# A change to a kernel

A Trainium2 kernel in raw Bass. Each change is traced through the code before it is run; then its result is given, and at the end why.

## The inputs

The reference program's inputs, by name, type and shape:

~~~text
L0_attn_x: float32 [4, 1024, 128]
L0_attn_ema_out: float32 [128]
L0_attn_logit_decay: float32 []
L0_attn_log_tau: float32 []
L0_attn_log_blend: float32 []
L0_attn_logit_blend_seq: float32 []
L0_ffn_router_W: float32 [128, 8]
L0_ffn_router_b: float32 [8]
L0_ffn_W1: float32 [8, 128, 512]
L0_ffn_b1: float32 [8, 512]
L0_ffn_W2: float32 [8, 512, 128]
L0_ffn_b2: float32 [8, 128]
L0_c: float32 [4, 128]
L0_wmod: float32 [128, 768]
~~~

## The kernel

This version passes the check below. Parts that the changes do not touch are left out, as marked.

~~~python
import concourse.bass as bass
from concourse import mybir
from contextlib import ExitStack
f32, bf16, i32 = mybir.dt.float32, mybir.dt.bfloat16, mybir.dt.int32
ALU = mybir.AluOpType
ACT = mybir.ActivationFunctionType
AX = mybir.AxisListType
B, T, D = 4, 1024, 128
P = 128
NT = T // P
H = NT // 2
HALVES = 2 * B
GROUPS = [((2 * b, 2 * b + 1), 2 * b + 3) for b in range(B - 1)] + [((HALVES - 2,), HALVES), ((HALVES - 1,), HALVES + 1)]
RING = 6
E, F = 8, 512
FC = F // P
TOKENS = B * T
TILES = (TOKENS + E * (P - 1)) // P
REGION = TOKENS + P
DUMMY = TILES - TOKENS // P
H2, X1, GG, TOK = 0, D, 2 * D, 3 * D
ROW = 3 * D + 4
LN_EPS = 1e-5
GELU_A = 0.044715
GELU_C = 0.7978845608028654
MASKED = -4.0
SLOTS = 6
WINDOWS, WINDOW = TILES // SLOTS + 1, SLOTS + 2
SA, CA, GA, SB, CB, GB = range(6)
MOD_PARTS = ((0, 2), (2, 6))
WARM = 10
CONSTS = 13
def wait_for(eng, sem, value):
    if not (isinstance(value, int) and value <= 0):
        eng.wait_ge(sem, value)
def build(nc, x_d, ema_d, decay_d, tau_d, blend_d, seq_d, rw_d, rb_d, w1_d, b1_d, w2_d, b2_d, c_d, wmod_d, out_d):
    ctx = ExitStack()
    with ctx:
        def sb(name, shape, dt=f32):
            return ctx.enter_context(nc.sbuf_tensor(name, shape, dt))
        def sem(name):
            return ctx.enter_context(nc.semaphore(name))
        rows_d = nc.dram_tensor("expert_rows", [E * REGION + DUMMY * P, ROW], f32, kind="Internal").ap()
# ... lines 44 to 48 left out
        ones_h = sb("ones_h", [P, P], bf16)
# ... lines 50 to 52 left out
        exp_base = sb("exp_base", [P, NT, E])
        row128 = sb("row128", [1, E, TOKENS // P])
        upto = sb("upto", [1, E, E])
        tile_no = sb("tile_no", [1, WINDOWS * WINDOW])
        tok_no = sb("tok_no", [P, B * NT], i32)
        pad_row = sb("pad_row", [P, ROW])
        w1 = sb("w1", [P, E * F])
# ... lines 60 to 96 left out
        on = sb("on", [P, NT, D])
# ... lines 98 to 117 left out
        top = sb("top", [P, NT])
# ... lines 119 to 122 left out
        hot_sum = sb("hot_sum", [P, E], bf16)
# ... lines 124 to 127 left out
        cnt = sb("cnt", [1, E])
        cmp1 = sb("cmp1", [1, E, TOKENS // P])
        ntile = sb("ntile", [1, E])
        cum = sb("cum", [1, E, E])
        tend = sb("tend", [1, E])
        past = sb("past", [1, WINDOWS * WINDOW, E])
        past_n = sb("past_n", [1, WINDOWS * WINDOW, E])
        ek = sb("ek", [1, WINDOWS * WINDOW])
        skipped = sb("skipped", [1, WINDOWS * WINDOW])
        rk = sb("rk", [1, WINDOWS * WINDOW])
        rk2 = sb("rk2", [1, WINDOWS * WINDOW])
        tile_exp = sb("tile_exp", [1, WINDOWS * WINDOW], i32)
        tile_row = sb("tile_row", [1, WINDOWS * WINDOW], i32)
        pad_at = sb("pad_at", [1, E], i32)
        tb = [sb(f"tb{s}", [P, ROW]) for s in range(SLOTS)]
        ob = [sb(f"ob{s}", [P, D]) for s in range(SLOTS)]
        tok = [sb(f"tok{s}", [P, 1], i32) for s in range(SLOTS)]
# ... lines 145 to 150 left out
        banks = ctx.enter_context(nc.psum_tensor("banks", [P, 8, 512], f32))
# ... lines 152 to 155 left out
        p_ema = banks[:, 6, 0:H]
        p_logit = banks[:, 7, 0:NT * E].rearrange("p (t e) -> p t e", e=E)
        p_rank = banks[:, 7, NT * E:2 * NT * E].rearrange("p (t e) -> p t e", e=E)
        p_count = banks[:, 7, 0:E]
        p_b1 = banks[:, 7, 2 * NT * E:2 * NT * E + E * FC]
        p_h2T = [banks[:, a, 0:P] for a in (0, 1)]
        p_hid = [banks[:, a, :] for a in (2, 3)]
        p_y = [banks[:, a, 0:D] for a in (6, 7)]
        names = """ld_c ld_wmod ld_small ld_ema ld_w1 ld_w2 ld_b ld_b1 dummy_out pads_out b1_T b1_ok
            pool_own consts ema_sq ema_ss ema_cl ema_rn ema_n c_T c_exp c_sil mod_raw mod4_ok mod_ps mod_sb
            scal_e scal_ok dve_prep
            bn1 mv1_d var1_d pw1 nb1 xn1_d hm1_d h1_d sq_d wg_d th_d out2_d og_d ss_d ssc_d pwn on_d
            tr1 onT_d ema_d2 sim_d mx_d mx0_d fam1_d fam_d nov_d gate_d x1_d bn2 mv2_d var2_d pw2 nb2 xn2_d hm2_d h2_d
            tr2 h2T_d rt_d lg_d lmax_d lz_d lexp_d lsum_d top_d cand_d cmin_d hot_d rank_d hotn_d hots_d pl_d pl2_d posf_d pos_d
            gg_d cnt_d tab_own table_d
            t_h2T t_h2s t_w1s t_hid t_hidb t_hidr t_y t_y1 t_y2 t_fin put_turn""".split()
        S = {n: sem(n) for n in names}
        ld_xa = [sem(f"ld_xa{i}") for i in range(2)]
        ld_xr = [sem(f"ld_xr{i}") for i in range(2)]
        rows_out = [sem(f"rows_out{i}") for i in range(RING)]
        loaded = [sem(f"loaded{s}") for s in range(SLOTS)]
        stored = [sem(f"stored{s}") for s in range(SLOTS)]
        block = ctx.enter_context(nc.Block())
        def mod(u, which):
            return mods[:, u // 2, which:which + 1, :].to_broadcast([P, H, D])
        def mods_of(eng, u):
            eng.wait_ge(S["mod_sb"], 2 * (u // 2) + 2)
        def half(buf, u):
            a = H * (u % 2)
# ... lines 185 to 189 left out
        def run_at(u, work):
            if 0 <= u < HALVES:
                work(u)
        def router_at(m, work):
            for g, (units, at) in enumerate(GROUPS):
                if at == m:
                    work(g)
# ... lines 197 to 200 left out
        def tile_at(i, j, d):
            q = 2 + j - d
            return 6 * i + q, q % SLOTS, i + q // SLOTS
        def steps(eng, step, table=None):
            def window(i):
                if table is None:
                    return None
                at = table[0:1, i * WINDOW:i * WINDOW + WINDOW] if isinstance(i, int) else \
                    table[0:1, bass.ds(i * WINDOW, WINDOW)]
                _, values = nc.values_load_multi_w_load_instructions(
                    at, engines=[eng.engine], min_val=0, max_val=E - 1,
                    skip_runtime_bounds_check_because="the table is clamped to the experts on chip")
                return values
            first = window(0)
            for j in range(4, SLOTS):
                step(-1, j, lambda d: first[2 + j - d - SLOTS])
            for j in range(SLOTS):
                step(0, j, lambda d: first[2 + j - d])
            with eng.Fori(1, (TILES - 3) // SLOTS) as i:
                now = window(i)
                for j in range(SLOTS):
                    step(i, j, lambda d: now[2 + j - d])
            last = window((TILES - 3) // SLOTS)
            for j in range(3):
                step((TILES - 3) // SLOTS, j, lambda d: last[2 + j - d])
        def lives(i, j, d):
            n = tile_at(i, j, d)[0]
            return not isinstance(n, int) or 0 <= n < TILES
        @block.sync
        def _(sp):
            sp.dma_start(c4[:, :], c_d).then_inc(S["ld_c"], 16)
            def load_xa(u):
                if u >= 2:
                    sp.wait_ge(S["xn1_d"], u - 1)
                sp.dma_start(half(xa, u), half_x(u)).then_inc(ld_xa[u % 2], 16)
            def load_xr(u):
                if u >= 2:
                    sp.wait_ge(S["x1_d"], u - 1)
                sp.dma_start(half(xr, u), half_x(u)).then_inc(ld_xr[u % 2], 16)
            load_xa(0)
            sp.dma_start(wmod[:, :], wmod_d).then_inc(S["ld_wmod"], 16)
            load_xa(1)
            load_xr(0)
            load_xr(1)
            sp.wait_ge(S["consts"], CONSTS)
            sp.dma_start(rows_d[E * REGION:E * REGION + DUMMY * P, :].rearrange("(j p) c -> p j c", p=P),
                         pad_row[:, :].unsqueeze(1).to_broadcast([P, DUMMY, ROW])).then_inc(S["dummy_out"], 16)
            load_xa(2)
            load_xa(3)
            for u in range(2, HALVES):
                if u + 2 < HALVES:
                    load_xa(u + 2)
                load_xr(u)
            def rows_of(i):
                at = tile_row[0:1, i * WINDOW:i * WINDOW + WINDOW] if isinstance(i, int) else \
                    tile_row[0:1, bass.ds(i * WINDOW, WINDOW)]
                _, values = nc.values_load_multi_w_load_instructions(
                    at, engines=[sp.engine], min_val=0, max_val=E * REGION + (DUMMY - 1) * P,
                    skip_runtime_bounds_check_because="a tile's rows lie in a region whatever the counts are")
                return values
            sp.wait_ge(S["table_d"], 1)
            _, pads = nc.values_load_multi_w_load_instructions(
                pad_at[0:1, :], engines=[sp.engine], min_val=0, max_val=E * REGION - P,
                skip_runtime_bounds_check_because="an expert has at most all tokens")
            for e in range(E):
                sp.dma_start(rows_d[bass.ds(pads[e], P), :], pad_row[:, :]).then_inc(S["pads_out"], 16)
            at = rows_of(0)
            for n, q in enumerate(rows_out):
                sp.wait_ge(q, 16 * H * len(range(n, HALVES, RING)))
            sp.wait_ge(S["pads_out"], 16 * E)
            sp.wait_ge(S["dummy_out"], 16)
            def load(i, slot, at):
                if not isinstance(i, int) or i > 0:
                    sp.wait_ge(S["t_fin"], (i - 1) * SLOTS + slot + 1)
                sp.dma_start(tb[slot][:, :], rows_d[bass.ds(at[slot], P), :]).then_inc(loaded[slot], 16)
            for slot in range(SLOTS):
                load(0, slot, at)
            with sp.Fori(1, TILES // SLOTS) as i:
                at = rows_of(i)
                for slot in range(SLOTS):
                    load(i, slot, at)
            at = rows_of(TILES // SLOTS)
            for slot in range(TILES % SLOTS):
                load(TILES // SLOTS, slot, at)
            for slot in range(SLOTS):
                sp.wait_ge(stored[slot], 16 * ((TILES - 1 - slot) // SLOTS + 1))
        @block.gpsimd
        def _(pool):
            own = [0]
            def chain(ins):
                own[0] += 1
                ins.then_inc(S["pool_own"], 1)
                pool.wait_ge(S["pool_own"], own[0])
            def const(ins):
                ins.then_inc(S["consts"], 1)
            chain(pool.memset(ident[:, :], 0.0))
# ... lines 297 to 322 left out
            const(pool.iota(exp_less8[:, :, :], [[0, NT], [1, E]], **{**big, "base": -E}))
            const(pool.iota(exp_base[:, :, :], [[0, NT], [REGION, E]], **big))
            const(pool.iota(row128[:, :, :], [[0, E], [P, TOKENS // P]], **big))
            const(pool.iota(tile_no[:, :], [[SLOTS, WINDOWS], [1, WINDOW]], **big))
            const(pool.iota(tok_no[:, :], [[P, B * NT]], base=0, channel_multiplier=1))
            def pow_half(out, in_, done):
                pool.tensor_tensor(out, in_, minus_half[:, 0:in_.shape[1]], ALU.pow).then_inc(done, 1)
            def rstd1_of(u):
                pool.wait_ge(S["var1_d"], u + 1)
# ... lines 332 to 382 left out
            last_row = pool.snap(TOKENS - 1)
            def put(i, j, _):
                if not lives(i, j, 2):
                    return
                n, slot, rnd = tile_at(i, j, 2)
                pool.wait_ge(S["t_fin"], n + 1)
                pool.sem_inc(S["put_turn"], 1)
                pool.indirect_dma_start(out_rows, bass.IndirectOffsetOnAxis(ap=tok[slot][:, :], axis=0),
                                        ob[slot][:, :], None, bounds_check=last_row, oob_is_err=False)\
                    .then_inc(stored[slot], 16)
            steps(pool, put)
        @block.scalar
        def _(act):
            act.dma_start(ema[:, 0:1], ema_d.unsqueeze(1)).then_inc(S["ld_ema"], 16)
            act.wait_ge(S["c_T"], 1)
            act.activation(sil[:, 0, :], banks[:, 7, 0:B], ACT.Exp, scale=-1.0).then_inc(S["c_exp"], 1)
            act.dma_start(scal[:, 0:1], tau_d.unsqueeze(0).to_broadcast([P, 1])).then_inc(S["ld_small"], 16)
            act.dma_start(scal[:, 1:2], blend_d.unsqueeze(0).to_broadcast([P, 1])).then_inc(S["ld_small"], 16)
            act.dma_start(scal[:, 2:3], seq_d.unsqueeze(0).to_broadcast([P, 1])).then_inc(S["ld_small"], 16)
            act.dma_start(rw[:, :], rw_d).then_inc(S["ld_small"], 16)
            act.dma_start(b1_rows[:, :], b1_d.rearrange("e (c p) -> (e c) p", p=P)).then_inc(S["ld_b1"], 16)
            act.dma_start(rb[:, :], rb_d.unsqueeze(0).to_broadcast([P, E])).then_inc(S["ld_small"], 16)
            def normed(u, src, out, rstd, nbias, done):
                for t in range(H):
                    at = H * (u % 2) + t
# ... lines 408 to 413 left out
            def normed2(u):
                act.wait_ge(S["nb2"], u + 1)
                wait_for(act, S["hm2_d"], u - 1)
                normed(u, lambda t: rows_ring[u % RING][:, t, X1:X1 + D], xn2, rstd2, nbias2, S["xn2_d"])
# ... lines 418 to 446 left out
            def h2T_out(u):
                act.wait_ge(S["tr2"], u + 1)
                if u >= 2:
                    act.wait_ge(S["rt_d"], group_of(u - 2)[0] + 1)
                a = T // 2 * (u % 2)
                act.activation(h2T[:, a:a + T // 2], p_h2, ACT.Copy).then_inc(S["h2T_d"], 1)
            def router_exp(g):
                act.wait_ge(S["lz_d"], g + 1)
                n = tiles_of(g)
                act.activation(lexp[:, 0:n, :], lz[:, 0:n, :], ACT.Exp).then_inc(S["lexp_d"], 1)
            def row_gates(u):
                g, first = group_of(u)
                act.wait_ge(S["top_d"], g + 1)
                mods_of(act, u)
                src = mods[:, u // 2, GB, :]
                rows = rows_ring[u % RING]
                wait_for(act, rows_out[u % RING], 16 * H * (u // RING))
                for t in range(H):
                    act.activation(rows[:, t, GG:GG + D], src, ACT.Copy, scale=top[:, first + t:first + t + 1])
                toks = tok_no[:, u * H:u * H + H]
                act.activation(rows[:, :, TOK:TOK + 1].bitcast(i32).squeeze(2), toks, ACT.Copy).then_inc(S["gg_d"], 1)
# ... lines 468 to 478 left out
            for m in range(-1, HALVES):
# ... lines 480 to 497 left out
                if m == 0:
                    act.wait_ge(S["b1_T"], 1)
                    act.activation(b1[:, :], p_b1, ACT.Copy).then_inc(S["b1_ok"], 1)
                run_at(m + 1, onT_out)
                run_at(m + 2, square)
# ... lines 503 to 505 left out
                router_at(m, router_exp)
                if m % 2 == 1:
                    run_at(m - 3, row_gates)
            normed2(HALVES - 1)
            router_exp(len(GROUPS) - 2)
            row_gates(HALVES - 3)
            h2T_out(HALVES - 1)
            row_gates(HALVES - 2)
            router_exp(len(GROUPS) - 1)
            row_gates(HALVES - 1)
            act.wait_ge(S["table_d"], 1)
            act.wait_ge(S["ld_w1"], 16)
            def tile_step(i, j, expert):
                if lives(i, j, 0):
                    n, slot, _ = tile_at(i, j, 0)
                    wait_for(act, S["t_hid"], n - 1)
                    act.activation(w1s[slot % 2][:, :], w1[:, bass.ds(expert(0) * F, F)], ACT.Copy).then_inc(S["t_w1s"], 1)
                    act.wait_ge(S["t_h2T"], n + 1)
                    act.activation(h2s[slot % 2][:, :], p_h2T[slot % 2], ACT.Copy).then_inc(S["t_h2s"], 1)
                if lives(i, j, 1):
                    n, slot, _ = tile_at(i, j, 1)
                    act.wait_ge(S["t_hidb"], n + 1)
                    wait_for(act, S["t_y"], n - 1)
                    act.activation(hid[slot % 2][:, :], hidb[slot % 2][:, :], ACT.Relu).then_inc(S["t_hidr"], 1)
            steps(act, tile_step, tile_exp)
        @block.vector
        def _(dve):
            prep = [0]
            def chain(ins):
                prep[0] += 1
                ins.then_inc(S["dve_prep"], 1)
                dve.wait_ge(S["dve_prep"], prep[0])
# ... lines 538 to 587 left out
                dve.tensor_reduce(mx[:, at:at + 1], p_sim[t % 2][:, 0:(at + 1) * P], AX.X, ALU.max).then_inc(S["mx_d"], 1)
# ... lines 589 to 597 left out
                dve.scalar_tensor_tensor(half(fam, u), half(mx, u), w_seq, fam1[:, :], ALU.mult, ALU.add).then_inc(S["fam_d"], 1)
# ... lines 599 to 616 left out
            def bias2(u):
                dve.wait_ge(S["pw2"], u + 1)
                wait_for(dve, S["xn2_d"], u - 1)
                dve.scalar_tensor_tensor(half(nbias2, u), half(mv2, u)[:, :, 0], -1.0, half(rstd2, u), ALU.mult, ALU.mult)\
                   .then_inc(S["nb2"], 1)
            def scale2(u):
                dve.wait_ge(S["xn2_d"], u + 1)
                dve.wait_ge(S["mod_sb"], 2 * (u // 2) + 2)
                wait_for(dve, S["h2_d"], u - 1)
                dve.tensor_tensor(half(hm2, u), half(xn2, u), mod(u, CB), ALU.mult).then_inc(S["hm2_d"], 1)
            def router_a(g):
                n = tiles_of(g)
                dve.wait_ge(S["rt_d"], g + 1)
                dve.tensor_tensor(lg[:, 0:n, :], p_logit[:, 0:n, :], rb[:, :].unsqueeze(1).to_broadcast([P, n, E]), ALU.add)\
                   .then_inc(S["lg_d"], 1)
                dve.wait_ge(S["lg_d"], g + 1)
                dve.tensor_reduce(lmax[:, 0:n], lg[:, 0:n, :], AX.X, ALU.max).then_inc(S["lmax_d"], 1)
                dve.wait_ge(S["lmax_d"], g + 1)
                dve.tensor_tensor(lz[:, 0:n, :], lg[:, 0:n, :], of_value(lmax[:, 0:n], E), ALU.subtract).then_inc(S["lz_d"], 1)
                dve.wait_ge(S["lz_d"], g + 1)
                dve.scalar_tensor_tensor(cand[:, 0:n, :], lz[:, 0:n, :], 0.0, exp_less8[:, 0:n, :], ALU.is_equal, ALU.mult)\
                   .then_inc(S["cand_d"], 1)
                dve.wait_ge(S["cand_d"], g + 1)
                dve.tensor_reduce(cmin[:, 0:n], cand[:, 0:n, :], AX.X, ALU.min).then_inc(S["cmin_d"], 1)
                dve.wait_ge(S["cmin_d"], g + 1)
                dve.tensor_tensor(hot[:, 0:n, :], exp_less8[:, 0:n, :], of_value(cmin[:, 0:n], E), ALU.is_equal).then_inc(S["hot_d"], 1)
            def router_b(g):
                n = tiles_of(g)
                dve.wait_ge(S["lexp_d"], g + 1)
                dve.tensor_reduce(lsum[:, 0:n], lexp[:, 0:n, :], AX.X, ALU.add).then_inc(S["lsum_d"], 1)
                dve.wait_ge(S["lsum_d"], g + 1)
                wait_for(dve, S["gg_d"], GROUPS[g][0][0])
                dve.reciprocal(top[:, 0:n], lsum[:, 0:n]).then_inc(S["top_d"], 1)
# ... lines 650 to 652 left out
                dve.tensor_tensor(placed[:, 0:n, :], p_rank[:, 0:n, :], exp_base[:, 0:n, :], ALU.add).then_inc(S["pl_d"], 1)
# ... lines 654 to 657 left out
                dve.tensor_tensor(hot_sum[:, :], hot_sum[:, :], hot_new[:, :], ALU.add).then_inc(S["hots_d"], 1)
# ... lines 659 to 686 left out
            dve.wait_ge(S["ema_ss"], 1)
            dve.tensor_scalar(ema[:, 2:3], banks[:, 6, 0:1], 1e-24, None, ALU.max).then_inc(S["ema_cl"], 1)
            dve.wait_ge(S["scal_e"], 2)
            chain(dve.tensor_scalar(scal2[:, 4:5], scal2[:, 0:1], -1.0, None, ALU.mult))
            chain(dve.tensor_scalar(scal[:, 1:3], scal2[:, 1:3], 1.0, None, ALU.add))
            chain(dve.reciprocal(scal2[:, 5:7], scal[:, 1:3]))
            dve.tensor_scalar(scal[:, 1:3], scal2[:, 5:7], -1.0, 1.0, ALU.mult, ALU.add).then_inc(S["scal_ok"], 1)
            dve.wait_ge(S["ema_rn"], 1)
            dve.tensor_tensor(ema[:, 1:2], ema[:, 0:1], ema[:, 3:4], ALU.mult).then_inc(S["ema_n"], 1)
            alpha, w_seq, not_alpha, not_w = scal2[:, 5:6], scal2[:, 6:7], scal[:, 1:2], scal[:, 2:3]
            dve.wait_ge(S["scal_ok"], 1)
            dve.wait_ge(S["consts"], CONSTS)
            chain(dve.tensor_scalar(tile_no[:, :], tile_no[:, :], float(TILES - 1), None, ALU.min))
            for m in range(-1, HALVES):
                run_at(m, lambda u: nearest(u, 0))
                router_at(m - 1, place)
# ... lines 703 to 716 left out
                run_at(m, stats2)
                run_at(m + 3, stats1)
                router_at(m, router_b)
            router_at(HALVES - 1, place)
            bias2(HALVES - 1)
            router_a(len(GROUPS) - 2)
            scale2(HALVES - 1)
            router_b(len(GROUPS) - 2)
            place(len(GROUPS) - 2)
            router_a(len(GROUPS) - 1)
            router_b(len(GROUPS) - 1)
            place(len(GROUPS) - 1)
            own = [0]
            def tab(ins):
                own[0] += 1
                ins.then_inc(S["tab_own"], 1)
                dve.wait_ge(S["tab_own"], own[0])
            dve.wait_ge(S["cnt_d"], 1)
            tab(dve.tensor_copy(cnt[:, :], p_count[0:1, :]))
            tab(dve.tensor_tensor(cmp1[:, :, :], cnt[:, :].unsqueeze(2).to_broadcast([1, E, TOKENS // P]), row128[:, :, :], ALU.is_gt))
            tab(dve.tensor_reduce(ntile[:, :], cmp1[:, :, :], AX.X, ALU.add))
            tab(dve.tensor_tensor(cum[:, :, :], upto[:, :, :], ntile[:, :].unsqueeze(1).to_broadcast([1, E, E]), ALU.mult))
            tab(dve.tensor_reduce(tend[:, :], cum[:, :, :], AX.X, ALU.add))
            tab(dve.tensor_tensor(past[:, :, :], tile_no[:, :].unsqueeze(2).to_broadcast([1, WINDOWS * WINDOW, E]),
                                  tend[:, :].unsqueeze(1).to_broadcast([1, WINDOWS * WINDOW, E]), ALU.is_ge))
            tab(dve.tensor_reduce(ek[:, :], past[:, :, :], AX.X, ALU.add))
            tab(dve.tensor_tensor(past_n[:, :, :], past[:, :, :], ntile[:, :].unsqueeze(1).to_broadcast([1, WINDOWS * WINDOW, E]), ALU.mult))
            tab(dve.tensor_reduce(skipped[:, :], past_n[:, :, :], AX.X, ALU.add))
            tab(dve.tensor_tensor(rk[:, :], tile_no[:, :], skipped[:, :], ALU.subtract))
            tab(dve.tensor_scalar(rk2[:, :], rk[:, :], float(P), None, ALU.mult))
            tab(dve.scalar_tensor_tensor(tile_row[:, :], ek[:, :], float(REGION), rk2[:, :], ALU.mult, ALU.add))
            tab(dve.tensor_scalar(tile_exp[:, :], ek[:, :], float(E - 1), None, ALU.min))
            dve.tensor_tensor(pad_at[:, :], cnt[:, :], exp_base[0:1, 0, :], ALU.add).then_inc(S["table_d"], 1)
            dve.wait_ge(S["table_d"], 1)
            dve.wait_ge(S["ld_b"], 16)
            dve.wait_ge(S["b1_ok"], 1)
            def tile_step(i, j, expert):
                if lives(i, j, 1):
                    n, slot, _ = tile_at(i, j, 1)
                    dve.wait_ge(S["t_hid"], n + 1)
                    wait_for(dve, S["t_hidr"], n - 1)
                    bias = b1[:, bass.ds(expert(1) * FC, FC)].unsqueeze(2).to_broadcast([P, FC, P])
                    dve.tensor_tensor(hidb[slot % 2][:, :].rearrange("p (c n) -> p c n", c=FC),
                                      p_hid[slot % 2].rearrange("p (c n) -> p c n", c=FC), bias, ALU.add)\
                       .then_inc(S["t_hidb"], 1)
                if lives(i, j, 2):
                    n, slot, rnd = tile_at(i, j, 2)
                    dve.wait_ge(S["t_y"], n + 1)
                    dve.tensor_tensor(y1[:, :], p_y[slot % 2], b2[:, bass.ds(expert(2) * D, D)], ALU.add).then_inc(S["t_y1"], 1)
                    wait_for(dve, stored[slot], rnd * 16)
                    dve.tensor_copy(tok[slot][:, :], tb[slot][:, TOK:TOK + 1].bitcast(i32))
                    dve.wait_ge(S["t_y1"], n + 1)
                    dve.tensor_tensor(y2[:, :], y1[:, :], tb[slot][:, GG:GG + D], ALU.mult).then_inc(S["t_y2"], 1)
                    dve.wait_ge(S["t_y2"], n + 1)
                    dve.tensor_tensor(ob[slot][:, :], y2[:, :], tb[slot][:, X1:X1 + D], ALU.add).then_inc(S["t_fin"], 1)
            steps(dve, tile_step, tile_exp)
        @block.tensor
        def _(pe):
            pe.wait_ge(S["consts"], 1)
            pe.wait_ge(S["ld_c"], 16)
            pe.transpose(banks[:, 7, 0:B], c4[:, :], ident[0:B, 0:B]).then_inc(S["c_T"], 1)
            pe.wait_ge(S["c_sil"], 1)
            pe.wait_ge(S["ld_wmod"], 16)
            pe.matmul(p_mod4[:, 0:512], sil[:, 3, :], wmod[:, 0:512], start=True, stop=True)
            pe.matmul(p_mod4[:, 512:6 * D], sil[:, 3, :], wmod[:, 512:6 * D], start=True, stop=True).then_inc(S["mod_raw"], 1)
            def spread(b, part):
                first, last = MOD_PARTS[part]
                pe.matmul(p_sim[(b + 1) % 2][:, 512 * part:512 * part + (last - first) * D], pick[:, b, :],
                          mod4[:, first:last, :].rearrange("b a d -> b (a d)"), start=True, stop=True).then_inc(S["mod_ps"], 1)
            pe.wait_ge(S["consts"], 3)
            pe.wait_ge(S["mod4_ok"], 1)
# ... lines 788 to 811 left out
            def turn_h2(u):
                pe.wait_ge(S["h2_d"], u + 1)
                wait_for(pe, S["h2T_d"], u)
                for t in range(H):
                    ins = pe.transpose(p_h2[:, t * P:(t + 1) * P], rows_ring[u % RING][:, t, H2:H2 + D], ident[:, :])
                ins.then_inc(S["tr2"], 1)
# ... lines 818 to 835 left out
            def ema_sims(u):
                wait_for(pe, S["fam_d"], u)
                a = T // 2 * (u % 2)
                for t in range(H):
# ... lines 840 to 842 left out
            def router(g):
                wait_for(pe, S["pl_d"], g)
                if g == 0:
                    pe.wait_ge(S["b1_ok"], 1)
                for n, u in enumerate(GROUPS[g][0]):
                    pe.wait_ge(S["h2T_d"], u + 1)
                    for t in range(H):
                        at = H * (u % 2) + t
                        ins = pe.matmul(p_logit[:, H * n + t, :], h2T[:, at * P:(at + 1) * P], rw[:, :], start=True, stop=True)
                ins.then_inc(S["rt_d"], 1)
            def rank(g):
                pe.wait_ge(S["hot_d"], g + 1)
                wait_for(pe, S["hots_d"], g)
                n = tiles_of(g)
                pe.matmul(p_rank[:, 0:n, :], before_h[:, :], hot[:, 0:n, :], start=True, stop=False)
                for t in range(n - 1):
                    pe.matmul(p_rank[:, t + 1:n, :], ones_h[:, :], hot[:, t:t + 1, :].to_broadcast([P, n - 1 - t, E]),
                              start=False, stop=False)
                pe.matmul(p_rank[:, 0:n, :], ones_h[:, :], hot_sum[:, :].unsqueeze(1).to_broadcast([P, n, E]),
                          start=False, stop=True).then_inc(S["rank_d"], 1)
            for m in range(-1, HALVES):
                run_at(m, sims)
                run_at(m, ema_sims)
                router_at(m, router)
                run_at(m, keep_warm)
                run_at(m + 1, turn_on)
                run_at(m - 1, turn_h2)
                router_at(m, rank)
            router(len(GROUPS) - 2)
            rank(len(GROUPS) - 2)
            turn_h2(HALVES - 1)
            router(len(GROUPS) - 1)
            rank(len(GROUPS) - 1)
            pe.wait_ge(S["pl_d"], len(GROUPS))
            pe.wait_ge(S["hots_d"], len(GROUPS))
            pe.matmul(p_count, ones_h[:, :], hot_sum[:, :], start=True, stop=True).then_inc(S["cnt_d"], 1)
            pe.wait_ge(S["table_d"], 1)
            pe.wait_ge(S["ld_w1"], 16)
            pe.wait_ge(S["ld_w2"], 16)
            def tile_step(i, j, expert):
                if lives(i, j, 0):
                    n, slot, rnd = tile_at(i, j, 0)
                    pe.wait_ge(loaded[slot], (rnd + 1) * 16)
                    wait_for(pe, S["t_h2s"], n - 1)
                    pe.transpose(p_h2T[slot % 2], tb[slot][:, H2:H2 + D], ident[:, :]).then_inc(S["t_h2T"], 1)
                if lives(i, j, 1):
                    n, slot, _ = tile_at(i, j, 1)
# ... lines 890 to 901 left out
                        ins = pe.matmul(p_y[slot % 2], hid[slot % 2][:, c * P:(c + 1) * P],
                                        w2[:, bass.ds(expert(2) * (FC * D) + c * D, D)], start=(c == 0), stop=(c == FC - 1))
                    ins.then_inc(S["t_y"], 1)
            steps(pe, tile_step, tile_exp)
_INS = ["L0_attn_x", "L0_attn_ema_out", "L0_attn_logit_decay", "L0_attn_log_tau", "L0_attn_log_blend",
        "L0_attn_logit_blend_seq", "L0_ffn_router_W", "L0_ffn_router_b", "L0_ffn_W1", "L0_ffn_b1", "L0_ffn_W2",
        "L0_ffn_b2", "L0_c", "L0_wmod"]
def kernel(**inputs):
# ... lines 910 to 914 left out
    for name in _INS:
# ... lines 916 to 918 left out
        args.append(nc.dram_tensor(f"in_{name}", a.shape, mybir.dt.from_np(a.dtype), kind="ExternalInput").ap())
    args.append(nc.dram_tensor("out_x", (B, T, D), f32, kind="ExternalOutput").ap())
# ... lines 921 to 923 left out
~~~

## The check

Each version is built for the chip and then run in the instruction-level simulator with its race detector on. The run must end, and the outputs must be finite and agree with the reference within bounds. A version can fail by a data race, a semaphore race, a deadlock, NaN or inf, wrong values, a read of memory that it has not written, or a refusal by the build. The simulator fills memory that was never written with NaN and refuses most reads of bytes that still belong to an earlier tile.

## Change 1, to the kernel above

~~~diff
--- before.py
+++ after.py
@@ -26,10 +26,13 @@
 MASKED = -4.0
 SLOTS = 6
 WINDOWS, WINDOW = TILES // SLOTS + 1, SLOTS + 2
+EARLY = (TOKENS // 2 - E * (P - 1)) // P
+LATE = (WINDOWS - 1) * WINDOW
+assert EARLY == WINDOW
 SA, CA, GA, SB, CB, GB = range(6)
 MOD_PARTS = ((0, 2), (2, 6))
 WARM = 10
-CONSTS = 13
+CONSTS = 15
 def wait_for(eng, sem, value):
     if not (isinstance(value, int) and value <= 0):
         eng.wait_ge(sem, value)
@@ -53,7 +56,8 @@
         exp_base = sb("exp_base", [P, NT, E])
         row128 = sb("row128", [1, E, TOKENS // P])
         upto = sb("upto", [1, E, E])
-        tile_no = sb("tile_no", [1, WINDOWS * WINDOW])
+        early_no = sb("early_no", [1, EARLY])
+        tile_no = sb("tile_no", [1, LATE])
         tok_no = sb("tok_no", [P, B * NT], i32)
         pad_row = sb("pad_row", [P, ROW])
         w1 = sb("w1", [P, E * F])
@@ -130,14 +134,30 @@
         ntile = sb("ntile", [1, E])
         cum = sb("cum", [1, E, E])
         tend = sb("tend", [1, E])
-        past = sb("past", [1, WINDOWS * WINDOW, E])
-        past_n = sb("past_n", [1, WINDOWS * WINDOW, E])
-        ek = sb("ek", [1, WINDOWS * WINDOW])
-        skipped = sb("skipped", [1, WINDOWS * WINDOW])
-        rk = sb("rk", [1, WINDOWS * WINDOW])
-        rk2 = sb("rk2", [1, WINDOWS * WINDOW])
+        past = sb("past", [1, LATE, E])
+        past_n = sb("past_n", [1, LATE, E])
+        ek = sb("ek", [1, LATE])
+        skipped = sb("skipped", [1, LATE])
+        rk = sb("rk", [1, LATE])
+        rk2 = sb("rk2", [1, LATE])
         tile_exp = sb("tile_exp", [1, WINDOWS * WINDOW], i32)
         tile_row = sb("tile_row", [1, WINDOWS * WINDOW], i32)
+        left = sb("left", [1, E])
+        beside = sb("beside", [1, E])
+        cnt0 = sb("cnt0", [1, E])
+        cmp0 = sb("cmp0", [1, E, TOKENS // 2 // P])
+        full = sb("full", [1, E])
+        cum0 = sb("cum0", [1, E, E])
+        fend = sb("fend", [1, E])
+        past0 = sb("past0", [1, EARLY, E])
+        past0_n = sb("past0_n", [1, EARLY, E])
+        ek0 = sb("ek0", [1, EARLY])
+        skipped0 = sb("skipped0", [1, EARLY])
+        rk0 = sb("rk0", [1, EARLY])
+        rk02 = sb("rk02", [1, EARLY])
+        room = sb("room", [1, E])
+        room2 = sb("room2", [1, E])
+        done = sb("done", [1, E + 1])
         pad_at = sb("pad_at", [1, E], i32)
         tb = [sb(f"tb{s}", [P, ROW]) for s in range(SLOTS)]
         ob = [sb(f"ob{s}", [P, D]) for s in range(SLOTS)]
@@ -156,18 +176,18 @@
         p_ema = banks[:, 6, 0:H]
         p_logit = banks[:, 7, 0:NT * E].rearrange("p (t e) -> p t e", e=E)
         p_rank = banks[:, 7, NT * E:2 * NT * E].rearrange("p (t e) -> p t e", e=E)
-        p_count = banks[:, 7, 0:E]
+        p_count = banks[:, 7, 3 * NT * E:3 * NT * E + E]
         p_b1 = banks[:, 7, 2 * NT * E:2 * NT * E + E * FC]
-        p_h2T = [banks[:, a, 0:P] for a in (0, 1)]
+        p_h2T = [banks[:, a, 0:P] for a in (0, 6)]
         p_hid = [banks[:, a, :] for a in (2, 3)]
-        p_y = [banks[:, a, 0:D] for a in (6, 7)]
+        p_y = [banks[:, a, 0:D] for a in (4, 5)]
         names = """ld_c ld_wmod ld_small ld_ema ld_w1 ld_w2 ld_b ld_b1 dummy_out pads_out b1_T b1_ok
             pool_own consts ema_sq ema_ss ema_cl ema_rn ema_n c_T c_exp c_sil mod_raw mod4_ok mod_ps mod_sb
             scal_e scal_ok dve_prep
             bn1 mv1_d var1_d pw1 nb1 xn1_d hm1_d h1_d sq_d wg_d th_d out2_d og_d ss_d ssc_d pwn on_d
             tr1 onT_d ema_d2 sim_d mx_d mx0_d fam1_d fam_d nov_d gate_d x1_d bn2 mv2_d var2_d pw2 nb2 xn2_d hm2_d h2_d
             tr2 h2T_d rt_d lg_d lmax_d lz_d lexp_d lsum_d top_d cand_d cmin_d hot_d rank_d hotn_d hots_d pl_d pl2_d posf_d pos_d
-            gg_d cnt_d tab_own table_d
+            gg_d cnt0_d cnt0_ok tab0_own table0_d cnt_d tab_own table_d
             t_h2T t_h2s t_w1s t_hid t_hidb t_hidr t_y t_y1 t_y2 t_fin put_turn""".split()
         S = {n: sem(n) for n in names}
         ld_xa = [sem(f"ld_xa{i}") for i in range(2)]
@@ -201,26 +221,25 @@
         def tile_at(i, j, d):
             q = 2 + j - d
             return 6 * i + q, q % SLOTS, i + q // SLOTS
-        def steps(eng, step, table=None):
-            def window(i):
-                if table is None:
-                    return None
-                at = table[0:1, i * WINDOW:i * WINDOW + WINDOW] if isinstance(i, int) else \
-                    table[0:1, bass.ds(i * WINDOW, WINDOW)]
-                _, values = nc.values_load_multi_w_load_instructions(
-                    at, engines=[eng.engine], min_val=0, max_val=E - 1,
-                    skip_runtime_bounds_check_because="the table is clamped to the experts on chip")
-                return values
-            first = window(0)
-            for j in range(4, SLOTS):
-                step(-1, j, lambda d: first[2 + j - d - SLOTS])
-            for j in range(SLOTS):
-                step(0, j, lambda d: first[2 + j - d])
+        def window(eng, table, i):
+            at = table[0:1, i * WINDOW:i * WINDOW + WINDOW] if isinstance(i, int) else \
+                table[0:1, bass.ds(i * WINDOW, WINDOW)]
+            top = E - 1 if table is tile_exp else E * REGION + (DUMMY - 1) * P
+            _, values = nc.values_load_multi_w_load_instructions(
+                at, engines=[eng.engine], min_val=0, max_val=top,
+                skip_runtime_bounds_check_because="the table is made on chip within these bounds whatever the counts are")
+            return values
+        def early_steps(eng, step):
+            eng.wait_ge(S["table0_d"], 1)
+            first = window(eng, tile_exp, 0)
+            return lambda s: step((s - 2) // SLOTS, (s - 2) % SLOTS, lambda d: first[s - d])
+        def late_steps(eng, step):
+            eng.wait_ge(S["table_d"], 1)
             with eng.Fori(1, (TILES - 3) // SLOTS) as i:
-                now = window(i)
+                now = window(eng, tile_exp, i)
                 for j in range(SLOTS):
                     step(i, j, lambda d: now[2 + j - d])
-            last = window((TILES - 3) // SLOTS)
+            last = window(eng, tile_exp, (TILES - 3) // SLOTS)
             for j in range(3):
                 step((TILES - 3) // SLOTS, j, lambda d: last[2 + j - d])
         def lives(i, j, d):
@@ -251,35 +270,36 @@
                 if u + 2 < HALVES:
                     load_xa(u + 2)
                 load_xr(u)
-            def rows_of(i):
-                at = tile_row[0:1, i * WINDOW:i * WINDOW + WINDOW] if isinstance(i, int) else \
-                    tile_row[0:1, bass.ds(i * WINDOW, WINDOW)]
-                _, values = nc.values_load_multi_w_load_instructions(
-                    at, engines=[sp.engine], min_val=0, max_val=E * REGION + (DUMMY - 1) * P,
-                    skip_runtime_bounds_check_because="a tile's rows lie in a region whatever the counts are")
-                return values
+            def load(i, slot, at):
+                if not isinstance(i, int) or i > 0:
+                    sp.wait_ge(S["t_fin"], (i - 1) * SLOTS + slot + 1)
+                sp.dma_start(tb[slot][:, :], rows_d[bass.ds(at[slot], P), :]).then_inc(loaded[slot], 16)
+            sp.wait_ge(S["table0_d"], 1)
+            at = window(sp, tile_row, 0)
+            for u in range(HALVES // 2):
+                sp.wait_ge(rows_out[u % RING], 16 * H)
+            for slot in range(SLOTS):
+                load(0, slot, at)
+            for slot in range(EARLY - SLOTS):
+                load(1, slot, at[SLOTS:])
             sp.wait_ge(S["table_d"], 1)
             _, pads = nc.values_load_multi_w_load_instructions(
                 pad_at[0:1, :], engines=[sp.engine], min_val=0, max_val=E * REGION - P,
                 skip_runtime_bounds_check_because="an expert has at most all tokens")
             for e in range(E):
                 sp.dma_start(rows_d[bass.ds(pads[e], P), :], pad_row[:, :]).then_inc(S["pads_out"], 16)
-            at = rows_of(0)
+            at = window(sp, tile_row, 1)
             for n, q in enumerate(rows_out):
                 sp.wait_ge(q, 16 * H * len(range(n, HALVES, RING)))
             sp.wait_ge(S["pads_out"], 16 * E)
             sp.wait_ge(S["dummy_out"], 16)
-            def load(i, slot, at):
-                if not isinstance(i, int) or i > 0:
-                    sp.wait_ge(S["t_fin"], (i - 1) * SLOTS + slot + 1)
-                sp.dma_start(tb[slot][:, :], rows_d[bass.ds(at[slot], P), :]).then_inc(loaded[slot], 16)
-            for slot in range(SLOTS):
-                load(0, slot, at)
-            with sp.Fori(1, TILES // SLOTS) as i:
-                at = rows_of(i)
+            for slot in range(EARLY - SLOTS, SLOTS):
+                load(1, slot, at)
+            with sp.Fori(2, TILES // SLOTS) as i:
+                at = window(sp, tile_row, i)
                 for slot in range(SLOTS):
                     load(i, slot, at)
-            at = rows_of(TILES // SLOTS)
+            at = window(sp, tile_row, TILES // SLOTS)
             for slot in range(TILES % SLOTS):
                 load(TILES // SLOTS, slot, at)
             for slot in range(SLOTS):
@@ -323,7 +343,9 @@
             const(pool.iota(exp_less8[:, :, :], [[0, NT], [1, E]], **{**big, "base": -E}))
             const(pool.iota(exp_base[:, :, :], [[0, NT], [REGION, E]], **big))
             const(pool.iota(row128[:, :, :], [[0, E], [P, TOKENS // P]], **big))
-            const(pool.iota(tile_no[:, :], [[SLOTS, WINDOWS], [1, WINDOW]], **big))
+            const(pool.iota(early_no[:, :], [[1, EARLY]], **big))
+            const(pool.iota(tile_no[:, :], [[SLOTS, WINDOWS - 1], [1, WINDOW]], **{**big, "base": SLOTS - EARLY}))
+            const(pool.memset(done[:, E:E + 1], 0.0))
             const(pool.iota(tok_no[:, :], [[P, B * NT]], base=0, channel_multiplier=1))
             def pow_half(out, in_, done):
                 pool.tensor_tensor(out, in_, minus_half[:, 0:in_.shape[1]], ALU.pow).then_inc(done, 1)
@@ -390,7 +412,13 @@
                 pool.indirect_dma_start(out_rows, bass.IndirectOffsetOnAxis(ap=tok[slot][:, :], axis=0),
                                         ob[slot][:, :], None, bounds_check=last_row, oob_is_err=False)\
                     .then_inc(stored[slot], 16)
-            steps(pool, put)
+            for n in range(SLOTS):
+                put(0, n, None)
+            with pool.Fori(1, (TILES - 3) // SLOTS) as i:
+                for j in range(SLOTS):
+                    put(i, j, None)
+            for j in range(3):
+                put((TILES - 3) // SLOTS, j, None)
         @block.scalar
         def _(act):
             act.dma_start(ema[:, 0:1], ema_d.unsqueeze(1)).then_inc(S["ld_ema"], 16)
@@ -506,15 +534,6 @@
                 router_at(m, router_exp)
                 if m % 2 == 1:
                     run_at(m - 3, row_gates)
-            normed2(HALVES - 1)
-            router_exp(len(GROUPS) - 2)
-            row_gates(HALVES - 3)
-            h2T_out(HALVES - 1)
-            row_gates(HALVES - 2)
-            router_exp(len(GROUPS) - 1)
-            row_gates(HALVES - 1)
-            act.wait_ge(S["table_d"], 1)
-            act.wait_ge(S["ld_w1"], 16)
             def tile_step(i, j, expert):
                 if lives(i, j, 0):
                     n, slot, _ = tile_at(i, j, 0)
@@ -527,7 +546,22 @@
                     act.wait_ge(S["t_hidb"], n + 1)
                     wait_for(act, S["t_y"], n - 1)
                     act.activation(hid[slot % 2][:, :], hidb[slot % 2][:, :], ACT.Relu).then_inc(S["t_hidr"], 1)
-            steps(act, tile_step, tile_exp)
+            normed2(HALVES - 1)
+            act.wait_ge(S["ld_w1"], 16)
+            early = early_steps(act, tile_step)
+            early(0)
+            router_exp(len(GROUPS) - 2)
+            row_gates(HALVES - 3)
+            early(1)
+            early(2)
+            h2T_out(HALVES - 1)
+            row_gates(HALVES - 2)
+            early(3)
+            router_exp(len(GROUPS) - 1)
+            row_gates(HALVES - 1)
+            for n in range(4, EARLY):
+                early(n)
+            late_steps(act, tile_step)
         @block.vector
         def _(dve):
             prep = [0]
@@ -696,7 +730,34 @@
             alpha, w_seq, not_alpha, not_w = scal2[:, 5:6], scal2[:, 6:7], scal[:, 1:2], scal[:, 2:3]
             dve.wait_ge(S["scal_ok"], 1)
             dve.wait_ge(S["consts"], CONSTS)
-            chain(dve.tensor_scalar(tile_no[:, :], tile_no[:, :], float(TILES - 1), None, ALU.min))
+            chain(dve.tensor_scalar(tile_no[:, :], tile_no[:, :], float(TILES - 1 - EARLY), None, ALU.min))
+            own0 = [0]
+            def tab0(ins):
+                own0[0] += 1
+                ins.then_inc(S["tab0_own"], 1)
+                dve.wait_ge(S["tab0_own"], own0[0])
+            def early_table():
+                dve.wait_ge(S["cnt0_d"], 1)
+                dve.tensor_copy(cnt0[:, :], p_count[0:1, :]).then_inc(S["cnt0_ok"], 1)
+                dve.wait_ge(S["cnt0_ok"], 1)
+                tab0(dve.tensor_tensor(cmp0[:, :, :], cnt0[:, :].unsqueeze(2).to_broadcast([1, E, TOKENS // 2 // P]),
+                                       row128[:, :, 1:TOKENS // 2 // P + 1], ALU.is_ge))
+                tab0(dve.tensor_reduce(full[:, :], cmp0[:, :, :], AX.X, ALU.add))
+                tab0(dve.tensor_tensor(cum0[:, :, :], upto[:, :, :], full[:, :].unsqueeze(1).to_broadcast([1, E, E]), ALU.mult))
+                tab0(dve.tensor_reduce(fend[:, :], cum0[:, :, :], AX.X, ALU.add))
+                dve.tensor_tensor(room[:, :], fend[:, :], full[:, :], ALU.subtract)
+                tab0(dve.tensor_tensor(past0[:, :, :], early_no[:, :].unsqueeze(2).to_broadcast([1, EARLY, E]),
+                                       fend[:, :].unsqueeze(1).to_broadcast([1, EARLY, E]), ALU.is_ge))
+                dve.tensor_scalar(room2[:, :], room[:, :], -1.0, float(EARLY), ALU.mult, ALU.add)
+                dve.tensor_reduce(ek0[:, :], past0[:, :, :], AX.X, ALU.add)
+                tab0(dve.tensor_tensor(past0_n[:, :, :], past0[:, :, :], full[:, :].unsqueeze(1).to_broadcast([1, EARLY, E]), ALU.mult))
+                dve.scalar_tensor_tensor(done[:, 0:E], room2[:, :], 0.0, full[:, :], ALU.max, ALU.min)
+                tab0(dve.tensor_reduce(skipped0[:, :], past0_n[:, :, :], AX.X, ALU.add))
+                tab0(dve.tensor_tensor(rk0[:, :], early_no[:, :], skipped0[:, :], ALU.subtract))
+                dve.tensor_scalar(tile_exp[:, 0:EARLY], ek0[:, :], float(E - 1), None, ALU.min)
+                tab0(dve.tensor_scalar(rk02[:, :], rk0[:, :], float(P), None, ALU.mult))
+                dve.scalar_tensor_tensor(tile_row[:, 0:EARLY], ek0[:, :], float(REGION), rk02[:, :], ALU.mult, ALU.add)\
+                   .then_inc(S["table0_d"], 1)
             for m in range(-1, HALVES):
                 run_at(m, lambda u: nearest(u, 0))
                 router_at(m - 1, place)
@@ -717,39 +778,36 @@
                 run_at(m, stats2)
                 run_at(m + 3, stats1)
                 router_at(m, router_b)
+                if m == HALVES - 2:
+                    early_table()
             router_at(HALVES - 1, place)
-            bias2(HALVES - 1)
-            router_a(len(GROUPS) - 2)
-            scale2(HALVES - 1)
-            router_b(len(GROUPS) - 2)
-            place(len(GROUPS) - 2)
-            router_a(len(GROUPS) - 1)
-            router_b(len(GROUPS) - 1)
-            place(len(GROUPS) - 1)
             own = [0]
             def tab(ins):
                 own[0] += 1
                 ins.then_inc(S["tab_own"], 1)
                 dve.wait_ge(S["tab_own"], own[0])
-            dve.wait_ge(S["cnt_d"], 1)
-            tab(dve.tensor_copy(cnt[:, :], p_count[0:1, :]))
-            tab(dve.tensor_tensor(cmp1[:, :, :], cnt[:, :].unsqueeze(2).to_broadcast([1, E, TOKENS // P]), row128[:, :, :], ALU.is_gt))
-            tab(dve.tensor_reduce(ntile[:, :], cmp1[:, :, :], AX.X, ALU.add))
-            tab(dve.tensor_tensor(cum[:, :, :], upto[:, :, :], ntile[:, :].unsqueeze(1).to_broadcast([1, E, E]), ALU.mult))
-            tab(dve.tensor_reduce(tend[:, :], cum[:, :, :], AX.X, ALU.add))
-            tab(dve.tensor_tensor(past[:, :, :], tile_no[:, :].unsqueeze(2).to_broadcast([1, WINDOWS * WINDOW, E]),
-                                  tend[:, :].unsqueeze(1).to_broadcast([1, WINDOWS * WINDOW, E]), ALU.is_ge))
-            tab(dve.tensor_reduce(ek[:, :], past[:, :, :], AX.X, ALU.add))
-            tab(dve.tensor_tensor(past_n[:, :, :], past[:, :, :], ntile[:, :].unsqueeze(1).to_broadcast([1, WINDOWS * WINDOW, E]), ALU.mult))
-            tab(dve.tensor_reduce(skipped[:, :], past_n[:, :, :], AX.X, ALU.add))
-            tab(dve.tensor_tensor(rk[:, :], tile_no[:, :], skipped[:, :], ALU.subtract))
-            tab(dve.tensor_scalar(rk2[:, :], rk[:, :], float(P), None, ALU.mult))
-            tab(dve.scalar_tensor_tensor(tile_row[:, :], ek[:, :], float(REGION), rk2[:, :], ALU.mult, ALU.add))
-            tab(dve.tensor_scalar(tile_exp[:, :], ek[:, :], float(E - 1), None, ALU.min))
-            dve.tensor_tensor(pad_at[:, :], cnt[:, :], exp_base[0:1, 0, :], ALU.add).then_inc(S["table_d"], 1)
-            dve.wait_ge(S["table_d"], 1)
-            dve.wait_ge(S["ld_b"], 16)
-            dve.wait_ge(S["b1_ok"], 1)
+            def table_a():
+                dve.wait_ge(S["cnt_d"], 1)
+                tab(dve.tensor_copy(cnt[:, :], p_count[0:1, :]))
+                tab(dve.tensor_tensor(cmp1[:, :, :], cnt[:, :].unsqueeze(2).to_broadcast([1, E, TOKENS // P]), row128[:, :, 0:TOKENS // P], ALU.is_gt))
+                tab(dve.tensor_reduce(ntile[:, :], cmp1[:, :, :], AX.X, ALU.add))
+                dve.tensor_tensor(beside[:, :], ntile[:, :], done[:, 1:E + 1], ALU.subtract)
+                tab(dve.tensor_tensor(left[:, :], ntile[:, :], done[:, 0:E], ALU.subtract))
+                tab(dve.tensor_tensor(cum[:, :, :], upto[:, :, :], left[:, :].unsqueeze(1).to_broadcast([1, E, E]), ALU.mult))
+                tab(dve.tensor_reduce(tend[:, :], cum[:, :, :], AX.X, ALU.add))
+            def table_b():
+                tab(dve.tensor_tensor(past[:, :, :], tile_no[:, :].unsqueeze(2).to_broadcast([1, LATE, E]),
+                                      tend[:, :].unsqueeze(1).to_broadcast([1, LATE, E]), ALU.is_ge))
+                tab(dve.tensor_reduce(ek[:, :], past[:, :, :], AX.X, ALU.add))
+                tab(dve.tensor_tensor(past_n[:, :, :], past[:, :, :], beside[:, :].unsqueeze(1).to_broadcast([1, LATE, E]), ALU.mult))
+                tab(dve.tensor_reduce(skipped[:, :], past_n[:, :, :], AX.X, ALU.add))
+                tab(dve.scalar_tensor_tensor(rk[:, :], tile_no[:, :], done[:, 0:1], skipped[:, :], ALU.add, ALU.subtract))
+                tab(dve.tensor_scalar(rk2[:, :], rk[:, :], float(P), None, ALU.mult))
+                tab(dve.scalar_tensor_tensor(tile_row[:, WINDOW:], ek[:, :], float(REGION), rk2[:, :], ALU.mult, ALU.add))
+                tab(dve.tensor_scalar(tile_exp[:, WINDOW:], ek[:, :], float(E - 1), None, ALU.min))
+                dve.tensor_copy(tile_exp[:, WINDOW:WINDOW + EARLY - SLOTS], tile_exp[:, SLOTS:EARLY])
+                dve.tensor_copy(tile_row[:, WINDOW:WINDOW + EARLY - SLOTS], tile_row[:, SLOTS:EARLY])
+                dve.tensor_tensor(pad_at[:, :], cnt[:, :], exp_base[0:1, 0, :], ALU.add).then_inc(S["table_d"], 1)
             def tile_step(i, j, expert):
                 if lives(i, j, 1):
                     n, slot, _ = tile_at(i, j, 1)
@@ -769,7 +827,28 @@
                     dve.tensor_tensor(y2[:, :], y1[:, :], tb[slot][:, GG:GG + D], ALU.mult).then_inc(S["t_y2"], 1)
                     dve.wait_ge(S["t_y2"], n + 1)
                     dve.tensor_tensor(ob[slot][:, :], y2[:, :], tb[slot][:, X1:X1 + D], ALU.add).then_inc(S["t_fin"], 1)
-            steps(dve, tile_step, tile_exp)
+            bias2(HALVES - 1)
+            router_a(len(GROUPS) - 2)
+            dve.wait_ge(S["ld_b"], 16)
+            dve.wait_ge(S["b1_ok"], 1)
+            early = early_steps(dve, tile_step)
+            early(0)
+            scale2(HALVES - 1)
+            router_b(len(GROUPS) - 2)
+            place(len(GROUPS) - 2)
+            early(1)
+            early(2)
+            early(3)
+            router_a(len(GROUPS) - 1)
+            router_b(len(GROUPS) - 1)
+            place(len(GROUPS) - 1)
+            early(4)
+            table_a()
+            early(5)
+            table_b()
+            early(6)
+            early(7)
+            late_steps(dve, tile_step)
         @block.tensor
         def _(pe):
             pe.wait_ge(S["consts"], 1)
@@ -844,6 +923,8 @@
                 wait_for(pe, S["pl_d"], g)
                 if g == 0:
                     pe.wait_ge(S["b1_ok"], 1)
+                if g == 2:
+                    pe.wait_ge(S["cnt0_ok"], 1)
                 for n, u in enumerate(GROUPS[g][0]):
                     pe.wait_ge(S["h2T_d"], u + 1)
                     for t in range(H):
@@ -864,21 +945,14 @@
                 run_at(m, sims)
                 run_at(m, ema_sims)
                 router_at(m, router)
+                if m == HALVES - 2:
+                    pe.wait_ge(S["pl_d"], 2)
+                    pe.wait_ge(S["hots_d"], 2)
+                    pe.matmul(p_count, ones_h[:, :], hot_sum[:, :], start=True, stop=True).then_inc(S["cnt0_d"], 1)
                 run_at(m, keep_warm)
                 run_at(m + 1, turn_on)
                 run_at(m - 1, turn_h2)
                 router_at(m, rank)
-            router(len(GROUPS) - 2)
-            rank(len(GROUPS) - 2)
-            turn_h2(HALVES - 1)
-            router(len(GROUPS) - 1)
-            rank(len(GROUPS) - 1)
-            pe.wait_ge(S["pl_d"], len(GROUPS))
-            pe.wait_ge(S["hots_d"], len(GROUPS))
-            pe.matmul(p_count, ones_h[:, :], hot_sum[:, :], start=True, stop=True).then_inc(S["cnt_d"], 1)
-            pe.wait_ge(S["table_d"], 1)
-            pe.wait_ge(S["ld_w1"], 16)
-            pe.wait_ge(S["ld_w2"], 16)
             def tile_step(i, j, expert):
                 if lives(i, j, 0):
                     n, slot, rnd = tile_at(i, j, 0)
@@ -902,7 +976,28 @@
                         ins = pe.matmul(p_y[slot % 2], hid[slot % 2][:, c * P:(c + 1) * P],
                                         w2[:, bass.ds(expert(2) * (FC * D) + c * D, D)], start=(c == 0), stop=(c == FC - 1))
                     ins.then_inc(S["t_y"], 1)
-            steps(pe, tile_step, tile_exp)
+            router(len(GROUPS) - 2)
+            pe.wait_ge(S["mx_d"], H * HALVES)
+            pe.wait_ge(S["fam_d"], HALVES)
+            pe.wait_ge(S["onT_d"], HALVES)
+            pe.wait_ge(S["ld_w1"], 16)
+            pe.wait_ge(S["ld_w2"], 16)
+            early = early_steps(pe, tile_step)
+            early(0)
+            rank(len(GROUPS) - 2)
+            early(1)
+            early(2)
+            turn_h2(HALVES - 1)
+            router(len(GROUPS) - 1)
+            early(3)
+            rank(len(GROUPS) - 1)
+            early(4)
+            pe.wait_ge(S["pl_d"], len(GROUPS))
+            pe.wait_ge(S["hots_d"], len(GROUPS))
+            pe.matmul(p_count, ones_h[:, :], hot_sum[:, :], start=True, stop=True).then_inc(S["cnt_d"], 1)
+            for n in range(5, EARLY):
+                early(n)
+            late_steps(pe, tile_step)
 _INS = ["L0_attn_x", "L0_attn_ema_out", "L0_attn_logit_decay", "L0_attn_log_tau", "L0_attn_log_blend",
         "L0_attn_logit_blend_seq", "L0_ffn_router_W", "L0_ffn_router_b", "L0_ffn_W1", "L0_ffn_b1", "L0_ffn_W2",
         "L0_ffn_b2", "L0_c", "L0_wmod"]
~~~

### Trace

1. The diff, in order.
 - Constants: `EARLY`, `LATE`, `CONSTS` 13 to 15.
 - SBUF: `early_no`; `tile_no`, `past`, `ek`, `rk` and others shrunk to `LATE`; sixteen small partition-0 buffers, `done` having E+1 columns.
 - PSUM: `p_count` to bank 7 columns 192:200, `p_h2T` to banks 0/6, `p_y` to 4/5.
 - Semaphores: `cnt0_d cnt0_ok tab0_own table0_d`.
 - `steps` split into `window`, `early_steps`, `late_steps`.
 - SP: eight early loads before `table_d`.
 - Pool: iotas, a memset of `done[:, E]`, an explicit put loop.
 - ACT, DVE, PE: early tile steps woven into the tail; `early_table`, `table_a`, `table_b`; a second count matmul at m=6.

2. Numbers. TILES = 5112//128 = 39, WINDOWS = 7, WINDOW = 8, EARLY = 1032//128 = 8, LATE = 48, so the assert holds. The `tile_no` iota has 6*8 = 48 elements. Consts: `early_no` and `done` are added and `tile_no` is only replaced, so 13+2 = 15. Both lie after `row128`, so the printed waits for 1 and 3 keep their meaning.

3. Step indexing. `early(s)` calls `step((s-2)//6, (s-2)%6)`; `tile_at` gives tile s-d. s=0 gives (-1,4), tile 0; s=7 gives (0,5), tiles 7, 6, 5 from `first[s-d]`. The late loop starts at i=1, j=0: tiles 8, 7, 6 from `now[2..0]`. Window 1 is table entries 8..15, tiles 6..13. The last is i=6, j=2: tile 38 at d=2. No tile is skipped or repeated. Pool's puts run tiles 0..5, 6..35, 36..38.

4. Are eight early tiles always full? `cmp0` compares `cnt0` with `row128[1:17]` = 128..2048, so `full` = floor(cnt0/128). Its sum is at least (2048-1016)/128, hence 8. Groups 0 and 1 are units 0..3, the first 2048 tokens, and `hot_sum` puts later groups behind them. Every early row is below `cnt0`.

5. Late table algebra. `done[e]` = min(max(8-(fend-full),0),full), summing to 8. For late number n = tile-8 and expert k, the sum of `beside` below k is sum(left)+done[0]-done[k], so `rk` = n-sum(left)+done[k], the next tile of k. For k=8, `done[8]`=0 and the dummy index is at most 30-24 = 6, within DUMMY=7. Window 1's first two numbers are -2 and -1 and could make negative rows; the two copies from `[SLOTS:EARLY]` overwrite entries 8 and 9 before `table_d`. Closed.

6. Same-engine reads on DVE, where the Trainium skill's VectorE page warns that drain alone does not make a read after a write safe. `room` is read by `room2` after the waited `past0`; `room2` by `done` after the waited `past0_n`; `ek0` by `tile_exp` after two waited operations; `rk02` is itself waited. `beside` is followed by waited `left`. ScalarE/VectorE queues being FIFO, the later completion covers the earlier write. The final copies read entries 6 and 7, written long before, and write over entries whose writers were waited. `done[:, E]` is covered by the `CONSTS` wait.

7. Operands. `rk` uses `done[:, 0:1]` as a [1,1] pointer scalar, all SBUF inputs starting at partition 0. `cnt0` reads one PSUM tensor into SBUF. Legal.

8. Count at m=6 in bank 7. PE waits `pl_d` 2 and `hots_d` 2, so DVE has read `p_rank` and finished `hot_sum`. DVE copies it after `cnt0_d`; `router(2)`, the next printed writer of the bank, waits `cnt0_ok`. Can `place(2)` change `hot_sum` under the matmul? DVE passed `cnt0_d` first. The start flag clears bits of the bank, but the rank group was already complete. Columns 192:200 miss `p_b1` at 128:160.

9. Tail banks. `p_h2T` uses 0 and 6, `p_hid` 2 and 3; PE waits `mx_d` 32, `fam_d` 8, `onT_d` 8 before them. `p_y` uses 4 and 5. Tile 0's result goes to bank 4 in `early(2)`, tile 1's to bank 5 in `early(3)`. Between them `turn_h2(7)` writes `p_h2`. If that is bank 5, `router(4)` waits `h2T_d` 8, so ACT has read it before `early(3)`. If it were bank 4, nothing would order it with DVE's read of `p_y[0]`. The definition is left out (lines 152 to 155). This stays a residual risk.

10. Deadlock at the table. DVE at the end of m=6 waits `cnt0_d`; PE issues it in m=6 after `rank(1)` of m=5 and `place(1)` at the top of DVE's m=6. `router(2)` in PE's m=7 waits for DVE's m=6 end. The bodies of `nearest` and `sims` are partly left out; no printed line makes DVE m=6 need PE m=7's router.

11. Woven tail. PE `early(0)` needs `loaded[0]`, from SP after `table0_d` and `rows_out[0..3]` at 64. Those scatters need row gates 0..3; the calls for odd units are partly left out. ACT's `normed2(7)` precedes its `early(0)`. DVE's `early(0)` has no live tile, so `scale2(7)` is not held by it. ACT then runs `router_exp(3)` and `row_gates(5)`, giving `router_b(3)` its `lexp_d` 4 and `gg_d` 6. PE `rank(3)` gives `place(3)`, which gives `pl_d` 4 to `router(4)`.

12. Next trips. ACT `early(2)` needs tile 1's `t_hidb` 2, from DVE `early(2)`, fed by PE `early(2)`, all before `turn_h2(7)`. ACT `h2T_out(7)` follows, releasing `router(4)` and PE `early(3)`. DVE `early(3)` gets `t_hid` 3 and `t_y` 2 there. `router_a(4)` has `rt_d` 5; `router_exp(4)` follows ACT `early(3)`; `router_b(4)` has `gg_d` 7 from `row_gates(6)`. `rank(4)`, `place(4)`, PE `early(4)` and the count follow, and `table_a` has `cnt_d`. No cycle.

13. Reloads. `load(1,0)` and `load(1,1)` wait `t_fin` 1 and 2, made in DVE `early(2)` and `early(3)`, before any `table_d`. PE `early(6)` and `early(7)` need exactly those. DVE finishes only tiles 0..5 early, round 0, so no `stored` wait depends on Pool's later puts.

14. DRAM. Early reads overlap in time with scatters of units 4..7 and the pad writes. Those go at or beyond `cnt0`, and pads at the final count, so bytes are disjoint. For `rows_out[0]` and unit 6, `row_gates(6)` waits for 64 first, so SP's wait for 64 can be met only by unit 0's four DMAs. Late loads still wait for all scatters, pads and dummy rows.

15. Names and weights. The parameters named `done` and the local `top` shadow safely. `ld_w1`, `ld_w2`, `ld_b` and `b1_ok` are waited before first use; their issue lines are partly left out. SBUF growth is about 1 KiB.

16. Weighing. No printed fault was found. The riskiest new access is `p_y[0]` in bank 4 around `turn_h2(7)`, with `p_y[1]` closed by `h2T_d` 8 in `router(4)` provided `p_h2` is bank 5. Forecast: the version should pass; a PSUM race or a hidden wait in the tail would be the likeliest alternative.

Verdict before the run: it passes the check (chance of passing: 75 in 100).

### Result

The version passed the check.

## Why change 1 passed

A near version deadlocked:

~~~text
DeadlockException: Deadlock detected!
simulate(): machine quiescent with 12 timeline(s) still parked — deadlock:
  Core 0: ACT waits for DVE, DVE waits for ACT.
  The program has branches, so an instruction said to be still to come may never run.
  Core 0: ACT is stuck at I-1134 (Activation, kernel.py:548): t_hidb (Sem196) is 0 and must be >= 1. DVE I-2215 (TensorTensor, kernel.py:817) would add 1, but comes 9 instructions after I-2200, where DVE is stuck; 14 more instructions would add to it.
[cut]
~~~

From that version to this one:

~~~diff
--- before.py
+++ after.py
@@ -552,7 +552,7 @@
             early(0)
             router_exp(len(GROUPS) - 2)
+            row_gates(HALVES - 3)
             early(1)
             early(2)
-            row_gates(HALVES - 3)
             h2T_out(HALVES - 1)
             row_gates(HALVES - 2)
~~~

The easiest break was the order of the woven ACT tail. There `row_gates(HALVES - 3)` stands before `early(1)`. On DVE, `router_b(len(GROUPS) - 2)` runs `wait_for(dve, S["gg_d"], GROUPS[g][0][0])`. Group 3 is unit 6, so it needs `gg_d` 6, and the gates of unit 5 give the sixth increment. The wait stands before `reciprocal`, which writes `top`, and `row_gates` reads `top`. DVE's `early(1)`, which makes tile 0's `t_hidb`, comes after that `router_b`.

The near version put `row_gates(HALVES - 3)` after `early(2)`. ACT's `early(1)` then waits `act.wait_ge(S["t_hidb"], n + 1)` with n = 0. The message shows this: `t_hidb` is 0 and must be at least 1, with ACT and DVE waiting on each other. DVE is stuck at I-2200, nine instructions before I-2215's add. The part of the message shown does not name its wait. The one moved call increments only `gg_d`, and in the printed DVE code only `router_b` waits on `gg_d`, so the wait is for `gg_d` at 5 of 6.

The rule comes from the code: each engine runs its stream in order, so an increment must precede any wait on its own engine that depends on it through another engine.

The trace in hindsight. The forecast was right. Step 11 decided it: it runs `row_gates(5)` after ACT's `early(0)`, ahead of the later tile steps, and ties it to `router_b(3)` and "`gg_d` 6". That is the order whose loss deadlocked the near version.

One false step: step 6, "`ek0` by `tile_exp` after two waited operations". Three waited ones lie between: `past0_n`, `skipped0` and `rk0`. The conclusion stands.

Step 9 rested on the left-out place of `p_h2`, steps 10 and 15 on partly left-out bodies. The pass settles these doubts for the simulator: no race in bank 4 and no hidden cycle was reported. It settles nothing for the chip.

To carry over. When tile steps are woven into an engine's tail, check for each wait moved ahead of an increment whether another engine must first pass that very increment, here `gg_d` against `t_hidb`.
